# A change to a kernel

A Trainium2 kernel in raw Bass. Each change is traced through the code before it is run; then its result is given, and at the end why.

## The inputs

From the reference program:

~~~python
kernel_name = 'mk_recurrent_d2_jaxref_r8_15bdc5'
~~~

The reference program's inputs, by name, type and shape:

~~~text
L0_attn_x: float32 [2, 1024, 256]
L0_attn_time_maa_x: float32 [1, 1, 256]
L0_attn_time_maa_w: float32 [1, 1, 256]
L0_attn_time_maa_k: float32 [1, 1, 256]
L0_attn_time_maa_v: float32 [1, 1, 256]
L0_attn_time_maa_r: float32 [1, 1, 256]
L0_attn_time_maa_g: float32 [1, 1, 256]
L0_attn_time_maa_w1: float32 [256, 160]
L0_attn_time_maa_w2: float32 [5, 32, 256]
L0_attn_time_decay: float32 [1, 1, 256]
L0_attn_time_decay_w1: float32 [256, 64]
L0_attn_time_decay_w2: float32 [64, 256]
L0_attn_time_faaaa: float32 [4, 64]
L0_attn_W_r: float32 [256, 256]
L0_attn_W_k: float32 [256, 256]
L0_attn_W_v: float32 [256, 256]
L0_attn_W_g: float32 [256, 256]
L0_attn_W_o: float32 [256, 256]
L0_attn_ln_gamma: float32 [256]
L0_attn_ln_beta: float32 [256]
L0_ffn_w_gate: float32 [256, 1024]
L0_ffn_w_up: float32 [256, 1024]
L0_ffn_w_down: float32 [1024, 256]
L1_attn_w_in: float32 [1024, 256]
L1_attn_w_param: float32 [1032, 256]
L1_attn_w_out: float32 [256, 512]
L1_ffn_w_gate: float32 [1024, 256]
L1_ffn_w_up: float32 [1024, 256]
L1_ffn_w_down: float32 [256, 1024]
~~~

## The kernel

This version passes the check below. Parts that the changes do not touch are left out, as marked.

~~~python
from contextlib import ExitStack
import concourse.bass as bass
from concourse import mybir
F32 = mybir.dt.float32
BF16 = mybir.dt.bfloat16
I8 = mybir.dt.int8
ALU = mybir.AluOpType
ACT = mybir.ActivationFunctionType
AX = mybir.AxisListType
P = 128
TOKENS, BATCH, C = 2048, 2, 256
T = 256
NT = TOKENS // T
NQ = T // P
CH = C // P
HEADS, HD = 4, 64
DMIX, NMIX, DDEC = 32, 5, 64
HID = 1024
# ... lines 19 to 30 left out
FILLS = [["xT", "mix_w", "dw", "k", "L0", "k0T", "p3g", "F0"],
         ["p0g", "mix_k", "p1g", "mix_g", "L1", "kv", "p3u", "yT"],
         ["p0u", "mix_r", "p1u", "r", "g", "p2g", "Y0", "s0"],
         ["a", "mix_v", "w", "v", "p2u", "Y1"],
         ["xT1", "csum", "C1", "bt0", "sc1", "ys1", "n1u", "n3u"],
         ["dt", "B0", "res0", "bt1", "sc3", "n0g", "n2g", "s1"],
         ["X0", "B1", "res1", "sc0", "st", "n0u", "n2u", "F1"],
         ["X1", "C0", "csT", "sc2", "ys0", "n1g", "n3g"]]
BANKS = len(FILLS)
RING = BANKS // 2
BANK = {n: b for b, names in enumerate(FILLS) for n in names}
NTH = {n: i + 1 for names in FILLS for i, n in enumerate(names)}
PER = [len(names) for names in FILLS]
LAST_FILLS = ["xT1", "dt", "X0", "X1", "csum", "B0", "B1", "C0", "C1", "n0g", "n0u", "n1g", "n1u", "res0", "res1",
# ... lines 45 to 54 stand in the diff
class Tile:
    def __init__(self, reg, off=0, first=False, last=False):
        self.reg, self.off, self.first, self.last = reg, off, first, last
    def count(self, per, n):
        return n + per * self.off if self.reg is None else self.reg * per + (n + per * self.off)
    def place(self, name):
        if self.last:
            i = LAST_FILLS.index(name)
            return i % BANKS, FILLED_BEFORE[i % BANKS] + i // BANKS + 1
        if self.first:
            return FIRST[name]
        b = BANK[name]
        return b, self.count(PER[b], NTH[name] + EXTRA[b])
    def at(self):
        return self.off if self.reg is None else self.reg + self.off
    def next(self):
        return Tile(self.reg, self.off + 1)
def build_block(nc, A):
    with ExitStack() as ctx:
        def sb(name, shape, dt=F32):
            return ctx.enter_context(nc.sbuf_tensor(name, shape, dt))
        def sem(name):
            return ctx.enter_context(nc.semaphore(name))
        W = {n: sb("sb_" + n, list(A[n].shape)) for n in A
             if n not in ("x", "out", "cs_dram", "x_dram", "w_mix2b", "w_dec2")}
        low = sb("sb_mix2b_dec2", [P, C])
        W["w_mix2b"], W["w_dec2"] = low[0:DMIX, :], low[DDEC:P, :]
        vec = W["vecs"]
# ... lines 83 to 85 left out
        before = sb("before", [P, P])
        head_reset = sb("head_reset", [P, NQ * SH])
        keep = sb("keep", [P, NT + 1])
        half_neg = sb("half_neg", [P, 8])
# ... lines 90 to 112 left out
        head_var = sb("head_var", [P, NQ * HEADS])
# ... lines 114 to 132 left out
        chunk_dec = sb("chunk_dec", [P, SCH])
        sp = [sb(f"sp{i}", [P, NQ * SH]) for i in range(4)]
        S1 = sb("S1", [P, SCH, SD])
        gate = sb("gate", [P, SH // 2, T])
        thB = [sb(f"thB{i}", [P, 512]) for i in range(2)]
        thFB = sb("thFB", [P, NQ * C])
        hidB = sb("hidB", [P, 8, T])
        Xnat = gate[:, :, :].rearrange("p a b -> p (a b)").rearrange("p (q n) -> p q n", q=NQ)
        Brow, Xrow = (hidB[:, 4 * i:4 * i + 4, :].rearrange("p a b -> p (a b)").rearrange(
            "p (q c d) -> p q c d", q=NQ, c=SCH) for i in range(2))
        xn1 = habs[:, 0:2, :]
        psum = ctx.enter_context(nc.psum_tensor("psum", [P, BANKS, 512], F32))
        def ps(t, name):
            return psum[:, t.place(name)[0], :]
        lev_pair = psum[:, BANK["L0"]:BANK["L0"] + 2, :]
        filled = [sem(f"filled{b}") for b in range(BANKS)]
        freed = [sem(f"freed{b}") for b in range(BANKS)]
        loads = {g: sem("loads_" + g) for g in ("vecs", "ffn0", "mix", "proj", "down0", "ssd", "ffn1")}
        x_loaded = sem("x_loaded")
        const_ready = sem("const_ready")
        masks_ready = sem("masks_ready")
        pool_step = sem("pool_step")
        act_step = sem("act_step")
        dve_step = sem("dve_step")
        passed = sem("passed")
        carry_ready = sem("carry_ready")
        xn_ready = sem("xn_ready")
        xn1_ready = sem("xn1_ready")
        xxx_ready = sem("xxx_ready")
        a_ready = sem("a_ready")
        mix_ready = sem("mix_ready")
        g_tanh = sem("g_tanh")
        lev_ready = sem("lev_ready")
        lev_done = sem("lev_done")
        lev_taken = sem("lev_taken")
# ... lines 168 to 220 left out
        def wait_freed(eng, t, name):
            b, n = t.place(name)
            eng.wait_ge(freed[b], n + 1)
        def free(ins, t, name):
            ins.then_inc(freed[t.place(name)[0]], 1)
        def flat(t):
            return t[:, :, :].rearrange("p a b -> p (a b)")
        def block_decay(s):
            return dec[:, BLOCKS[s]:BLOCKS[s] + CH * T // s]
        cs_dram, x_dram = A["cs_dram"], A["x_dram"]
        def rounds(eng, one):
            one(Tile(None, 0, first=True), None)
            with eng.Fori(1, NT) as it:
                one(Tile(it), Tile(it, -1))
            one(None, Tile(None, NT - 1, last=True))
        @block.sync
        def _(sp_):
            def load(names, group):
# ... lines 239 to 244 stand in the diff
                sp_.wait_ge(s, value)
                sp_.sem_inc(passed, 1)
            def one(a, b, last=False):
                if a:
                    wait(xn_ready, a.count(1, 1))
                    sp_.dma_start(X[:, :, :], tokens("x", a.at() * T if last else a.next().at() * T)).then_inc(x_loaded, 16)
                    wait(x1_saved, a.count(1, 1))
                    if b:
                        wait(xn1_ready, b.count(1, 1))
                    sp_.dma_start(x1[:, :, :], tokens("x", a.at() * T)).then_inc(x1_loaded, 16)
                if b:
                    wait_freed(sp_, b, "X1")
                    sp_.sem_inc(passed, 1)
                    wait(X_rows, b.count(16, 16))
                    sp_.dma_start(x_dram.rearrange("(q p n) -> p q n", q=NQ, p=P), Xnat).then_inc(X_stored, 16)
                    wait_freed(sp_, b, "csum")
                    sp_.sem_inc(passed, 1)
                    wait(cs_loaded, b.count(64, 16))
                    sp_.dma_start(cs_dram.rearrange("(q p h) -> p q h", q=NQ, p=P), cs_nat[:, :, :]).then_inc(cs_stored, 16)
                    wait(cs_stored, b.count(16, 32))
                    sp_.dma_start(cs16[:, :], cs_dram.rearrange("(c p) -> c p", p=P)).then_inc(cs_loaded, 16)
                    sp_.dma_start(flat(cs_row), cs_dram.partition_broadcast(P)).then_inc(cs_loaded, 16)
                    n = SEQ_T * SH
                    for q in range(NQ):
                        sp_.dma_start(cs_half[64 * q:64 * q + 64, :],
                                      cs_dram[q * n:(q + 1) * n].partition_broadcast(64)).then_inc(cs_loaded, 16)
                    wait(X_stored, b.count(16, 32))
                    sp_.dma_start(Xrow.rearrange("p q c d -> p (q c) d"),
                                  x_dram.rearrange("(c p d) -> p c d", p=P, d=SD)).then_inc(X_rows, 16)
                    wait(out_ready, b.count(1, 2))
                    sp_.dma_start(tokens("out", b.at() * T), thFB[:, :].rearrange("p (q c) -> p q c", q=NQ)).then_inc(
                        out_stored, 16)
            for s in (X_rows, X_stored, cs_stored, cs_loaded, out_stored):
                sp_.sem_inc(s, 16)
            for s in (x1_saved, out_ready):
# ... lines 280 to 288 stand in the diff
            one(Tile(None, 0, first=True), None)
            with sp_.Fori(1, NT - 1) as it:
                one(Tile(it), Tile(it, -1))
            one(Tile(None, NT - 1), Tile(None, NT - 2), last=True)
            one(None, Tile(None, NT - 1, last=True))
            sp_.wait_ge(out_stored, 16 * (NT + 1))
        @block.gpsimd
        def _(pool):
            steps = Steps(pool, pool_step)
            def did(ins):
                steps.did(ins)
                steps.after()
            g = nc.gpsimd
            did(g.memset(ident[:, :], 0.0))
            did(g.affine_select(out=ident[:, :], in_=ident[:, :], compare_op=ALU.not_equal, fill=1.0, base=0,
                                pattern=[[-1, P]], channel_multiplier=1))
            did(g.memset(half_neg[:, :], -0.5))
            g.memset(rstd[:, :], 1.0).then_inc(const_ready, 1)
            def rsqrt(count, out=rstd, var=var_eps, n=NQ):
                pool.wait_ge(var_ready, count)
                g.tensor_tensor(out[:, :], var[:, :], half_neg[:, 0:n], ALU.pow).then_inc(rstd_ready, 1)
            pool.wait_ge(const_ready, 2)
# ... lines 311 to 336 left out
            def one(a, b):
                if b:
                    pool.wait_ge(cs_loaded, b.count(64, 80))
                    pool.sem_inc(passed, 1)
                    g.affine_select(out=cs_row[:, :, :], in_=cs_row[:, :, :], compare_op=ALU.is_ge, fill=NEG, base=0,
                                    pattern=[[0, NQ * SCH], [1, P]], channel_multiplier=-1).then_inc(cs_masked, 1)
                if a:
                    rsqrt(a.count(3, 2))
                if b:
                    pool.wait_ge(cs_half_exp, b.count(1, 1))
                    wait_freed(pool, b, "C1")
                    g.tensor_tensor(cs_half[:, :], cs_half[:, :], BC[:, 1, :, :].rearrange("p t h -> p (t h)"),
                                    ALU.mult).then_inc(Cdec_ready, 1)
                if a:
                    rsqrt(a.count(3, 3), head_rstd, head_var, NQ * HEADS)
                    rsqrt(a.count(3, 4))
                steps.restart()
            rounds(pool, one)
        @block.scalar
        def _(act):
            steps = Steps(act, act_step)
            a_ = nc.scalar
            def ffn_tanh(t, name, buf, ready, made=None):
# ... lines 360 to 362 left out
                a_.activation(buf[:, :], ps(t, name + "g")[:, :], ACT.Tanh, scale=0.5).then_inc(ready, 1)
            def ffn_abs(t, n):
                wait_freed(act, t, f"p{n}u")
                if n >= 2:
                    act.wait_ge(beats_ready, t.count(1, 1))
                i = 2 * (n % 2)
                a_.activation(habs[:, i:i + 2, :], hid[:, 2 * n:2 * n + 2, :], ACT.Abs).then_inc(abs_ready, 1)
            def copy(t, dst, name, parts):
                wait_filled(act, t, name)
                free(a_.activation(dst, ps(t, name)[:, :].rearrange("p (h t) -> p h t", h=parts), ACT.Identity), t, name)
            def bc(t, name, which, pair):
                wait_filled(act, t, name)
                src = ps(t, name)[:, :].rearrange("p (m s t) -> p m s t", m=2, s=NQ)
                for par in range(2):
                    for s in range(NQ):
                        cols = BC[64 * s:64 * s + 64, which, :, :].rearrange("p t (m e) -> p e m t", e=2)
                        ins = a_.activation(cols[:, par, 2 * pair:2 * pair + 2, :],
                                            src[64 * par:64 * par + 64, :, s, :], ACT.Identity)
                free(ins, t, name)
            def x_copy(t, q):
                act.wait_ge(X_stored, t.count(16, 16))
                wait_filled(act, t, f"X{q}")
                free(a_.activation(Xnat[:, q, :], ps(t, f"X{q}")[:, :], ACT.Identity), t, f"X{q}")
            def xnT_copy(t):
                wait_filled(act, t, "xT")
                free(a_.activation(xnT[:, :, 1:T + 1], ps(t, "xT")[:, :].rearrange("p (h t) -> p h t", h=CH),
                                   ACT.Identity), t, "xT")
            def one(a, b):
                def res_tanhs(n):
                    wait_filled(act, b, f"res{n}")
                    a_.activation(gate[:, 2 * n:2 * n + 2, :].rearrange("p a b -> p (a b)"), ps(b, f"res{n}")[:, :],
                                  ACT.Tanh, scale=0.5).then_inc(res_tanh, 1)
                def L_exps(s):
                    act.wait_ge(cs_masked, b.count(1, 1))
                    for n in range(s * SCH, (s + 1) * SCH):
                        ins = a_.activation(cs_row[:, n, :], cs_row[:, n, :], ACT.Exp, bias=cs_col[:, n:n + 1])
                    ins.then_inc(L_exp, 1)
                def rank_tanh():
                    wait_filled(act, a, "a")
                    a_.activation(aT[:, :], ps(a, "a")[:, 0:T], ACT.Tanh).then_inc(a_ready, 1)
                    free(a_.activation(aT4, ps(a, "a")[0:DMIX, T:2 * T], ACT.Tanh), a, "a")
                def x1_kept():
                    act.wait_ge(x1_ready, b.count(1, 1))
                    act.wait_ge(out_ready, b.count(1, 1))
                    a_.activation(flat(x1_prev), flat(x1), ACT.Identity).then_inc(x1_saved, 1)
                def softplus():
                    wait_filled(act, b, "dt")
                    steps.did(a_.activation(sp[0][:, :], ps(b, "dt")[:, 0:NQ * SH], ACT.Abs))
                    steps.after()
                    steps.did(a_.activation(sp[1][:, :], sp[0][:, :], ACT.Exp, scale=-1.0))
                    steps.after()
                    a_.activation(sp[2][:, :], sp[1][:, :], ACT.Ln, bias=1.0).then_inc(soft_ready, 1)
                def decay_tanh():
                    wait_filled(act, a, "dw")
                    free(a_.activation(decT, ps(a, "dw")[DDEC:P, 0:T], ACT.Tanh), a, "dw")
                def decay_exp():
                    wait_filled(act, a, "w")
                    for h in range(CH):
                        ins = a_.activation(dec[:, h * T:(h + 1) * T], ps(a, "w")[:, h * T:(h + 1) * T], ACT.Exp,
                                            bias=vec[:, 2 * VEC["decay"] + h:2 * VEC["decay"] + h + 1])
                    free(ins, a, "w")
                def block_decays():
                    act.wait_ge(sums_ready, a.count(1, 1))
                    a_.activation(dec[:, :], dec[:, :], ACT.Exp, scale=-1.0).then_inc(dec_ready, 1)
                def receptances():
                    wait_filled(act, a, "r")
                    a_.activation(flat(rT), ps(a, "r")[:, :], ACT.Identity)
                    for h in range(CH):
                        u0 = 2 * VEC["bonus"] + h
                        ins = a_.activation(rU[:, h, :], ps(a, "r")[:, h * T:(h + 1) * T], ACT.Identity,
                                            scale=vec[:, u0:u0 + 1])
                    free(ins, a, "r")
                def gate_tanh():
                    wait_filled(act, a, "g")
                    a_.activation(flat(gT), ps(a, "g")[:, :], ACT.Tanh, scale=0.5).then_inc(g_tanh, 1)
                def sums_exp():
                    act.wait_ge(cs_loaded, b.count(64, 80))
                    steps.did(a_.activation(chunk_dec[:, :], cs_half[:, :].rearrange("p (c w) -> p c w", w=P)[:, :, P - 1],
                                            ACT.Exp))
                    steps.after()
                    a_.activation(cs_half[:, :], cs_half[:, :], ACT.Exp).then_inc(cs_half_exp, 1)
                def others():
                    wait_filled(act, a, "L0")
                    wait_filled(act, a, "L1")
                    for e in range(2):
                        free(a_.activation(other[:, e, :, :].rearrange("p g x -> p (g x)"), lev_pair[0:64, e, 0:CH * NQ * 64],
                                           ACT.Identity), a, f"L{e}")
                def end_exp():
                    act.wait_ge(end_arg, b.count(1, 1))
                    a_.activation(to_end[:, :], to_end[:, :], ACT.Exp).then_inc(to_end_ready, 1)
                def squares():
                    act.wait_ge(yc_ready, a.count(1, 1))
                    a_.activation(flat(ysq), flat(yc), ACT.Square).then_inc(ysq_ready, 1)
                def ffn_tanh_0():
                    wait_filled(act, a, "F0")
                    a_.activation(thF[:, :], ps(a, "F0")[:, :], ACT.Tanh, scale=0.25).then_inc(thF_ready, 1)
                def out_scaled():
                    wait_filled(act, a, "yT")
                    for h in range(CH):
                        g0, b0 = 2 * VEC["gamma"] + h, 2 * VEC["beta"] + h
                        ins = a_.activation(ynT[:, h, :], ps(a, "yT")[:, h * T:(h + 1) * T], ACT.Identity,
                                            scale=vec[:, g0:g0 + 1], bias=vec[:, b0:b0 + 1])
                    free(ins, a, "yT")
# ... lines 466 to 468 left out
                def ffn_tanh_1():
                    act.wait_ge(out_stored, b.count(16, 16))
                    wait_filled(act, b, "F1")
                    a_.activation(thFB[:, :], ps(b, "F1")[:, :], ACT.Tanh, scale=0.25).then_inc(thFB_ready, 1)
                if a and b:
# ... lines 474 to 479 left out
                    ffn_abs(a, 0)
# ... lines 481 to 485 left out
                    ffn_abs(a, 1)
                    block_decays()
                    receptances()
# ... lines 489 to 493 left out
                    gate_tanh()
# ... lines 495 to 505 left out
                    copy(a, y[:, :, :], "Y0", NQ)
                    ffn_abs(a, 2)
                    ffn_abs(a, 3)
# ... lines 509 to 511 left out
                    ffn_tanh_0()
                    out_scaled()
                    ffn_tanh(b, "n2", thB[0], thB_ready, "n0")
                    ffn_tanh(b, "n3", thB[1], thB_ready, "n1")
                    next_copied()
                    ffn_tanh_1()
                elif a:
                    rank_tanh()
                    ffn_tanh(a, "p0", th[0], th_ready)
                    decay_tanh()
                    ffn_tanh(a, "p1", th[1], th_ready)
                    ffn_abs(a, 0)
                    decay_exp()
                    copy(a, kT[:, :, :], "k", CH)
                    block_decays()
                    receptances()
                    copy(a, v[:, :, :], "v", NQ)
                    ffn_abs(a, 1)
                    gate_tanh()
                    ffn_tanh(a, "p2", th[0], th_ready, "p0")
                    ffn_tanh(a, "p3", th[1], th_ready, "p1")
                    ffn_abs(a, 2)
                    others()
                    ffn_abs(a, 3)
                    copy(a, k0n[:, :, :], "k0T", NQ)
                    copy(a, y[:, :, :], "Y0", NQ)
                    squares()
                    ffn_tanh_0()
                    out_scaled()
                    next_copied()
                else:
                    copy(b, xn1T[:, :, :], "xT1", CH)
                    x1_kept()
                    softplus()
                    x_copy(b, 0)
                    x_copy(b, 1)
                    bc(b, "B0", 0, 0)
                    bc(b, "B1", 0, 1)
                    bc(b, "C0", 1, 0)
                    bc(b, "C1", 1, 1)
                    ffn_tanh(b, "n0", thB[0], thB_ready)
                    ffn_tanh(b, "n1", thB[1], thB_ready)
                    act.wait_ge(X_stored, b.count(16, 32))
                    res_tanhs(0)
                    res_tanhs(1)
                    sums_exp()
                    end_exp()
                    L_exps(0)
                    L_exps(1)
                    ffn_tanh(b, "n2", thB[0], thB_ready, "n0")
# ... lines 562 to 569 stand in the diff
        def _(dve):
            steps = Steps(dve, dve_step)
            did, after = steps.did, steps.after
            d = nc.vector
            for t in (flat(xnT), own[:, :, :, :].rearrange("p a b c -> p (a b c)"), S[:, :, :, :].rearrange("p a b c -> p (a b c)")):
                did(d.memset(t, 0.0))
            for t in (head_reset[:, :], keep[:, :]):
                did(d.memset(t, 1.0))
            after()
            for t in (head_reset[:, :].rearrange("p (a b) -> p a b", b=SH)[:, :, 0:1],
                      keep[:, 0:NT].rearrange("p (a b) -> p a b", b=NT // BATCH)[:, :, 0:1]):
                did(d.memset(t, 0.0))
            after()
            dve.sem_inc(const_ready, 1)
# ... lines 584 to 600 left out
            dve.wait_ge(const_ready, 2)
# ... lines 602 to 604 left out
            dve.wait_ge(loads["vecs"], 16)
# ... lines 606 to 616 left out
            def hidden_p(t, n):
                hidden(t, f"p{n}", n, th[n % 2], th_ready, hid)
            def hidden_n(t, n):
                hidden(t, f"n{n}", n, thB[n % 2], thB_ready, hid if t.last else hidB)
            def mix_scaled(t, f):
                wait_filled(dve, t, "mix_" + f)
                for h in range(CH):
                    ins = d.scalar_tensor_tensor(out=mixed[f][:, h, :], in0=ps(t, "mix_" + f)[:, h * T:(h + 1) * T],
                                                 scalar=vcol("maa_" + f, h), in1=dxT[:, h, :],
                                                 op0=ALU.add, op1=ALU.mult)
                    if h == 0:
                        did(ins)
                free(ins, t, "mix_" + f)
            def mix_add(t, f):
                wait_freed(dve, t, "mix_" + f)
                d.tensor_tensor(mixed[f][:, :, :], mixed[f][:, :, :], xnT[:, :, 1:T + 1],
                                ALU.add).then_inc(mix_ready, 1)
# ... lines 634 to 658 left out
            def level_step(t, n):
                dve.wait_ge(lev_done, t.count(6, n + 1))
                if n == 0:
                    dve.sem_inc(passed, 1)
                    taken = did(d.copy_predicated(own[:, :, :, :].rearrange("p e g x -> p e (g x)"),
                                                  same[:, :].rearrange("p (e x) -> p e x", e=2), lev_pair[:, :, 0:256]))
                for ins in level_update(t, LEVELS[n]):
                    did(ins)
                if n == 0:
                    after(taken)
                level_take(n, 256 if n == 0 else 0).then_inc(lev_ready, 1)
            def last_update(t):
                wait_filled(dve, t, "L0")
                wait_filled(dve, t, "L1")
# ... lines 673 to 675 left out
            def sparse_compare(t, m, i):
                if i == 0:
                    dve.wait_ge(abs_ready, t.count(4, 2 * m + 2))
                first, count = (0, 3, 5)[i], 3 - i
                did(d.tensor_tensor(beats[:, first:first + count, :], habs[:, i:i + 1, :].to_broadcast([P, count, T]),
# ... lines 681 to 686 left out
            def sparse_sums():
                did(d.tensor_tensor(wins[:, 0:2, :], b3[:, :, 0, :], b3[:, :, 1, :], ALU.add))
                did(d.tensor_tensor(wins[:, 2:4, :], beats[:, 1:3, :], beats[:, 3:5, :], ALU.add))
# ... lines 690 to 694 left out
            def sparse_count():
                sparse_sums()
# ... lines 697 to 706 left out
            def differences(t):
                wait_freed(dve, t, "xT")
# ... lines 709 to 716 left out
            def one(a, b):
# ... lines 718 to 724 left out
                def next_stats():
                    dve.wait_ge(x_loaded, a.count(16, 32))
                    norm_stats(X)
# ... lines 728 to 731 left out
                def gate_0():
                    dve.wait_ge(g_tanh, a.count(1, 1))
                    free(d.scalar_tensor_tensor(out=flat(gT), in0=flat(gT), scalar=1.0, in1=ps(a, "g")[:, :],
                                                op0=ALU.add, op1=ALU.mult), a, "g")
                def states_0():
                    wait_filled(dve, a, "kv")
                    kv = ps(a, "kv")[:, :].rearrange("p (q h c) -> p q h c", q=NQ, h=CH)
                    for q in range(NQ):
                        if q:
                            after()
                        for h in range(CH):
                            whole = BLOCKS[128] + h * NQ + q
                            for par in range(2):
                                r, cols = slice(64 * par, 64 * par + 64), slice(64 * par, 64 * par + 64)
                                ins = d.scalar_tensor_tensor(out=S[r, q + 1, h, cols], in0=S[r, q, h, cols],
                                                             scalar=dec[r, whole:whole + 1], in1=kv[r, q, h, cols],
# ... lines 748 to 750 left out
                    free(ins, a, "kv")
                y3, yc3, ysq3 = (flat(t).rearrange("p (n d) -> p n d", d=HD) for t in (y, yc, ysq))
                def centred():
                    wait_freed(dve, a, "Y0")
                    wait_filled(dve, a, "Y1")
                    free(d.tensor_tensor(flat(y), flat(y), ps(a, "Y1"), ALU.add), a, "Y1")
                    wait_freed(dve, a, "Y1")
# ... lines 758 to 763 left out
                def variances():
# ... lines 765 to 767 left out
                    d.tensor_scalar(head_var[:, :], gsum[:, :], 1.0 / HD, GN_EPS, ALU.mult, ALU.add).then_inc(var_ready, 1)
# ... lines 769 to 776 left out
                def out_gated():
                    wait_freed(dve, a, "yT")
                    d.tensor_tensor(flat(ygT), flat(ynT), flat(gT), ALU.mult).then_inc(yg_ready, 1)
                def residual_0():
                    wait_filled(dve, a, "s0")
                    wait_freed(dve, a, "F0")
                    free(d.tensor_tensor(thF[:, :], thF[:, :], ps(a, "s0")[:, :], ALU.mult), a, "s0")
                    wait_freed(dve, a, "s0")
# ... lines 785 to 858 left out
                if a and b:
                    state_kept()
                    hidden_p(a, 0)
                    mix_scaled(a, "w")
                    mix_add(a, "w")
                    mix_scaled(a, "k")
                    prefixes()
                    mix_scaled(a, "r")
                    mix_add(a, "k")
                    mix_scaled(a, "v")
                    mix_add(a, "r")
                    hidden_p(a, 1)
                    sums()
                    mix_add(a, "v")
                    decay_sums(a)
                    mix_scaled(a, "g")
                    mix_add(a, "g")
                    dve.wait_ge(dec_ready, a.count(1, 1))
                    level_step(a, 0)
                    next_stats()
                    level_step(a, 1)
                    sparse_compare(a, 0, 0)
                    level_step(a, 2)
                    sparse_compare(a, 0, 1)
                    sparse_compare(a, 0, 2)
                    level_step(a, 3)
                    sparse_sums()
                    level_step(a, 4)
                    sparse_rest()
                    level_step(a, 5)
                    gate_0()
# ... lines 890 to 894 left out
                    hidden_p(a, 2)
# ... lines 896 to 898 left out
                    hidden_p(a, 3)
# ... lines 900 to 904 left out
                    sparse_select(1)
                    centred()
                    hidden_n(b, 0)
                    variances()
                    hidden_n(b, 1)
                    out_normed()
                    next_normed()
                    ffn_gate_0()
                    out_gated()
                    hidden_n(b, 2)
                    residual_0()
                    hidden_n(b, 3)
                    normed_1()
                    differences(a.next())
# ... lines 919 to 937 stand in the diff
                    sparse_compare(a, 0, 0)
                    level_step(a, 1)
# ... lines 940 to 960 stand in the diff
                    next_normed()
                    ffn_gate_0()
                    out_gated()
                    residual_0()
                    differences(a.next())
                    normed_1()
                else:
                    prefixes()
                    sums()
                    hidden_n(b, 0)
                    hidden_n(b, 1)
                    res_gate(0)
                    res_gate(1)
                    end_args()
                    B_decayed()
# ... lines 976 to 983 left out
            differences(Tile(None, 0, first=True))
            rounds(dve, one)
        @block.tensor
        def _(pe):
# ... lines 988 to 1004 left out
            def packed(n, width):
                return lambda h, c, w: W[n][:, h * width + c:h * width + c + w]
            def halves_of(t):
                return lambda h: t[:, h, :]
            def hidden_pair(t, name, w, pair, x):
                weights_first(t, name, packed(w, HID), CH, [2 * pair * P, (2 * pair + 1) * P], x)
            def project_p(t, n, suffix):
                hidden_pair(t, f"p{n}{suffix}", {"g": "f_gate", "u": "f_up"}[suffix], n, lambda h: xnT[:, h, 1:T + 1])
            def ffn_p(t, n):
                project_p(t, n, "g")
                project_p(t, n, "u")
# ... lines 1016 to 1018 left out
            def ffn_down(t, name, w, units):
                project(t, name, [(q * C, P, [units[:, m, q * P:(q + 1) * P] for m in range(8)],
                                   [W[w][:, m * C:(m + 1) * C] for m in range(8)]) for q in range(NQ)])
# ... lines 1022 to 1031 left out
            def mix_four(t):
                for f in "wkrv":
                    open_bank(t, "mix_" + f)
                for h in range(CH):
                    for f in "wkrv":
                        r = slice(32 * FEAT[f], 32 * FEAT[f] + 32)
                        ins = t_.matmul(ps(t, "mix_" + f)[:, h * T:(h + 1) * T], W["w_mix2a"][r, h * P:(h + 1) * P],
# ... lines 1039 to 1041 left out
            def mix_g(t):
                project(t, "mix_g", [(h * T, P, [W["w_mix2b"][:, h * P:(h + 1) * P]], [aT4]) for h in range(CH)])
            def proj(t, f):
                i = "rkvgo".index(f)
                weights_first(t, f, lambda h, c, w: W["w_rkvgo"][:, i * 2 * C + h * C + c:i * 2 * C + h * C + c + w],
# ... lines 1047 to 1058 left out
            def level_first(t):
                open_bank(t, "L0")
                open_bank(t, "L1")
# ... lines 1062 to 1079 left out
            def y_products(t):
                open_bank(t, "Y0")
                open_bank(t, "Y1")
                for q in range(NQ):
                    for h in range(CH):
                        n = q * C + h * P
                        t_.matmul(ps(t, "Y1")[:, n:n + P], rT[:, h, q * P:(q + 1) * P], S[:, q, h, :],
                                  start=(n == 0), stop=False, skip_group_check=True)
                lo, hi = slice(0, 64), slice(64, P)
                for q in range(NQ):
                    for hd in range(HEADS):
                        e, g, c = hd % 2, (hd // 2) * NQ + q, slice(hd * HD, hd * HD + HD)
                        out = slice(q * C + hd * HD, q * C + hd * HD + HD)
                        t_.matmul(ps(t, "Y0")[lo, out], own[lo, e, g, :], v[lo, q, c], start=True, stop=True,
                                  skip_group_check=True)
                        last_1 = t_.matmul(ps(t, "Y1")[hi, out], own[hi, e, g, :], v[hi, q, c], start=False, stop=True,
                                           skip_group_check=True)
                        last_0 = t_.matmul(ps(t, "Y0")[hi, out], other[:, e, g, :], v[lo, q, c], start=True, stop=True,
                                           skip_group_check=True)
                close_bank(last_0, t, "Y0")
                close_bank(last_1, t, "Y1")
            def tokens_first(w, width, q, col):
                return (col, P, [xn1T[:, h, q * P:(q + 1) * P] for h in range(CH)],
                        [W[w][:, h * width:(h + 1) * width] for h in range(CH)])
# ... lines 1104 to 1138 left out
                            ins[s] = t_.matmul(y_out(t, s, c, par), S1[r, c, :], cd[:, par, :], start=False, stop=True,
                                               skip_group_check=True)
                for s in range(NQ):
                    close_bank(ins[s], t, f"ys{s}")
            def loaded(first, group, count):
                if first:
                    pe.wait_ge(loads[group], 16 * count)
            def one(a, b):
                first_a, first_b = not b, a and b and (a.reg is not None)
                def rank_mix():
                    pe.wait_ge(xxx_ready, a.count(1, 1))
                    loaded(first_a, "mix", 3)
                    w1 = packed("w_mix1", NMIX * DMIX)
                    project(a, "a", [(0, P, [w1(h, 0, P) for h in range(CH)], [xxxT[:, h, :] for h in range(CH)]),
# ... lines 1153 to 1159 stand in the diff
                    mix_four(a)
                def decay_in():
                    loaded(first_a, "proj", 3)
                    pe.wait_ge(mix_ready, a.count(5, 1))
                    project(a, "dw", [(0, DDEC, [W["w_dec1"][:, h * DDEC:(h + 1) * DDEC] for h in range(CH)],
                                       [mixed["w"][:, h, :] for h in range(CH)])], first_row=DDEC)
                def decay_out():
                    wait_freed(pe, a, "dw")
                    project(a, "w", [(h * T, P, [W["w_dec2"][:, h * P:(h + 1) * P]], [decT]) for h in range(CH)])
# ... lines 1169 to 1177 stand in the diff
                    pe.wait_ge(mix_ready, a.count(5, 4))
                    project(a, "v", [(q * C, P, [mixed["v"][:, h, q * P:(q + 1) * P] for h in range(CH)],
                                      [W["w_rkvgo"][:, 4 * C + h * C:4 * C + (h + 1) * C] for h in range(CH)])
                                     for q in range(NQ)])
                def gate_in():
                    pe.wait_ge(mix_ready, a.count(5, 5))
                    proj(a, "g")
                def first_levels():
                    wait_freed(pe, a, "k")
                    wait_freed(pe, a, "r")
                    level_first(a)
                def keys_turned():
                    pe.wait_ge(k0_ready, a.count(1, 1))
                    open_bank(a, "k0T")
# ... lines 1192 to 1196 left out
                def chunk_states():
# ... lines 1198 to 1200 left out
                    project(a, "kv", [(q * C + h * P, P, [k0n[:, q, h * P:(h + 1) * P]], [v[:, q, h * P:(h + 1) * P]])
                                      for q in range(NQ) for h in range(CH)])
                def outputs():
                    wait_freed(pe, a, "kv")
                    wait_freed(pe, a, "L0")
                    wait_freed(pe, a, "L1")
                    pe.wait_ge(q0_ready, a.count(1, 1))
                    y_products(a)
                def down_0():
                    loaded(first_a, "down0", 1)
                    pe.wait_ge(sparse_ready, a.count(2, 2))
                    ffn_down(a, "F0", "f_down", hid)
                def out_turned():
                    pe.wait_ge(yn_ready, a.count(1, 1))
                    transposes(a, "yT", y)
                def out_0():
                    pe.wait_ge(yg_ready, a.count(1, 1))
                    project(a, "s0", [(q * C, P, [ygT[:, h, q * P:(q + 1) * P] for h in range(CH)],
                                       [W["w_rkvgo"][:, 8 * C + h * C:8 * C + (h + 1) * C] for h in range(CH)])
                                      for q in range(NQ)])
                def next_turned():
                    pe.wait_ge(xn_ready, a.count(1, 2))
                    transposes(a.next(), "xT", xn)
# ... lines 1224 to 1226 left out
                def steps_and_X0():
                    loaded(first_b, "ssd", 6)
# ... lines 1229 to 1271 left out
                def across():
# ... lines 1273 to 1276 left out
                    loaded(first_b, "ffn1", 3)
                def out_1():
                    wait_freed(pe, b, "ys0")
                    wait_freed(pe, b, "ys1")
                    project(b, "s1", [(q * C, P, [gate[:, m, q * P:(q + 1) * P] for m in range(SH // 2)],
                                       [W["w_sout"][:, m * C:(m + 1) * C] for m in range(SH // 2)])
                                      for q in range(NQ)])
                if a and b:
                    gates_0()
                    turned_1()
                    rank_mix()
                    steps_and_X0()
                    mixes()
                    X1()
                    decay_in()
                    ffn_p(a, 1)
# ... lines 1293 to 1298 stand in the diff
                    ssd_proj(b, "B0", "w_B", 0)
                    ssd_proj(b, "B1", "w_B", 1)
                    level(a, 1)
                    ssd_proj(b, "C0", "w_C", 0)
                    level(a, 2)
                    ssd_proj(b, "C1", "w_C", 1)
                    level(a, 3)
                    gate_in()
                    level(a, 4)
                    ssd_proj(b, "res0", "w_res", 0)
                    level(a, 5)
                    ssd_proj(b, "res1", "w_res", 1)
                    level_last(a)
                    project_p(a, 2, "g")
# ... lines 1313 to 1315 left out
                    project_p(a, 2, "u")
                    chunk_states()
                    project_p(a, 3, "g")
                    scores(0)
                    project_p(a, 3, "u")
                    scores(1)
                    states()
                    outputs()
                    within()
                    across()
                    ffn_n(b, 0)
                    ffn_n(b, 1)
                    down_0()
                    out_turned()
                    ffn_n(b, 2)
                    out_0()
                    ffn_n(b, 3)
                    next_turned()
# ... lines 1334 to 1342 stand in the diff
                    keys()
# ... lines 1344 to 1350 stand in the diff
                    project_p(a, 2, "u")
                    level(a, 3)
                    project_p(a, 3, "g")
# ... lines 1354 to 1359 stand in the diff
                    outputs()
                    down_0()
                    out_turned()
                    out_0()
                    next_turned()
                else:
                    turned_1()
                    steps_and_X0()
                    X1()
                    carries()
                    for name, w in (("B", "w_B"), ("C", "w_C")):
                        for half in range(2):
                            ssd_proj(b, f"{name}{half}", w, half)
                    ffn_n(b, 0)
# ... lines 1374 to 1389 left out
            pe.wait_ge(const_ready, 2)
            pe.wait_ge(xn_ready, 1)
            transposes(Tile(None, 0, first=True), "xT", xn)
            rounds(pe, one)
# ... lines 1394 to 1397 left out
def _layout(np, v):
    pre = "L0_attn_"
    vecs = np.stack([v[pre + n].reshape(C) for n in
                     ("time_maa_x", "time_maa_w", "time_maa_k", "time_maa_v", "time_maa_r", "time_maa_g",
                      "time_decay", "time_faaaa", "ln_gamma", "ln_beta")])
    out = {"x": v[pre + "x"].reshape(TOKENS, C),
           "vecs": vecs.reshape(len(VEC), CH, P).transpose(2, 0, 1).reshape(P, len(VEC) * CH),
# ... lines 1405 to 1410 left out
    def units(w):
        return w.reshape(C, 2, P, 4).transpose(0, 1, 3, 2).reshape(C, HID)
    out["f_gate"] = _tiles(np, units(v["L0_ffn_w_gate"]))
    out["f_up"] = _tiles(np, units(v["L0_ffn_w_up"]))
# ... lines 1415 to 1442 left out
~~~

## The check

Each version is built for the chip and then run in the instruction-level simulator with its race detector on. The run must end, and the outputs must be finite and agree with the reference within bounds. A version can fail by a data race, a semaphore race, a deadlock, NaN or inf, wrong values, a read of memory that it has not written, or a refusal by the build. The simulator fills memory that was never written with NaN and refuses most reads of bytes that still belong to an earlier tile. The race detector takes semaphore waits and drains, with what follows from them, as order. Queue order serves between TensorE's matmuls and transposes, except in the row-tile case below; on another engine it does not order a compute instruction's write after an earlier compute instruction's read, whatever the distance. It also counts as data races, when nothing orders them, two engines on one PSUM bank and 32-partition quadrant, reads included; two matmuls from different row tiles of one tiling mode into one bank and quadrant; and two Pool instructions in which different Q7 cores both read or both write the same 16 partitions, the cores being counted from each operand's start partition. A wait on an engine's compute instruction covers its earlier compute instructions. Most reads of SBUF or PSUM bytes last written under another tensor's name are refused, padding included.

## Change 1, to the kernel above

~~~diff
--- before.py
+++ after.py
@@ -45,10 +45,10 @@
               "csT", "bt0", "bt1", "sc0", "sc2", "sc1", "sc3", "n2g", "n2u", "st", "n3g", "n3u", "ys0", "ys1", "F1",
               "s1"]
 FIRST_FILLS = [["xT", "mix_w", "dw", "k", "L0", "k0T", "F0"],
-               ["mix_k", "mix_g", "L1", "kv", "yT"],
+               ["mix_k", "L1", "kv", "yT"],
                ["mix_r", "r", "g", "Y0", "s0"],
                ["a", "mix_v", "w", "v", "Y1"],
-               ["p0g", "p2g"], ["p0u", "p2u"], ["p1g", "p3g"], ["p1u", "p3u"]]
+               ["p0g", "mix_g", "p2g"], ["p0u", "p2u"], ["p1g", "p3g"], ["p1u", "p3u"]]
 FIRST = {n: (b, i + 1) for b, names in enumerate(FIRST_FILLS) for i, n in enumerate(names)}
 EXTRA = [len(names) - (PER[b] if b < RING else 0) for b, names in enumerate(FIRST_FILLS)]
 FILLED_BEFORE = [EXTRA[b] + (NT * PER[b] + (b == BANK["xT"]) if b < RING else (NT - 1) * PER[b]) for b in range(BANKS)]
@@ -239,6 +239,10 @@
                 for n in names:
                     dst = W[n] if n in ("w_mix2b", "w_dec2") else W[n][:, :]
                     sp_.dma_start(dst, A[n]).then_inc(loads[group], 16)
+            def ffn_units(first, end, group):
+                for n in ("f_gate", "f_up"):
+                    sp_.dma_start(W[n].rearrange("p (h c) -> p h c", h=CH)[:, :, first:end],
+                                  A[n].rearrange("p (h c) -> p h c", h=CH)[:, :, first:end]).then_inc(loads[group], 16)
             def tokens(name, first):
                 return A[name][bass.ds(first, T), :].rearrange("(q p) c -> p q c", p=P)
             def wait(s, value):
@@ -280,9 +284,10 @@
                 sp_.sem_inc(s, 1)
             sp_.dma_start(X[:, :, :], tokens("x", 0)).then_inc(x_loaded, 16)
             load(["vecs"], "vecs")
+            ffn_units(0, 2 * P, "ffn0")
             load(["w_mix1", "w_mix2a", "w_mix2b"], "mix")
-            load(["f_gate", "f_up"], "ffn0")
             load(["w_dec1", "w_dec2", "w_rkvgo"], "proj")
+            ffn_units(2 * P, HID, "ffn0")
             load(["f_down"], "down0")
             load(["w_dt", "w_X", "w_B", "w_C", "w_res", "w_sout"], "ssd")
             load(["n_gate", "n_up", "n_down"], "ffn1")
@@ -562,8 +567,9 @@
                     ffn_tanh(b, "n3", thB[1], thB_ready, "n1")
                     ffn_tanh_1()
                 steps.restart()
+            act.wait_ge(const_ready, 2)
+            a_.activation(head_var[:, :], half_neg[:, :], ACT.Identity)
             act.wait_ge(loads["vecs"], 16)
-            act.wait_ge(const_ready, 2)
             xnT_copy(Tile(None, 0, first=True))
             rounds(act, one)
         @block.vector
@@ -919,19 +925,17 @@
                     result()
                 elif a:
                     state_kept()
-                    hidden_p(a, 0)
                     mix_scaled(a, "w")
                     mix_add(a, "w")
                     mix_scaled(a, "k")
                     mix_add(a, "k")
+                    hidden_p(a, 0)
                     mix_scaled(a, "r")
                     mix_add(a, "r")
                     mix_scaled(a, "v")
                     mix_add(a, "v")
                     decay_sums(a)
                     hidden_p(a, 1)
-                    mix_scaled(a, "g")
-                    mix_add(a, "g")
                     dve.wait_ge(masks_ready, 1)
                     dve.wait_ge(dec_ready, a.count(1, 1))
                     level_step(a, 0)
@@ -940,21 +944,21 @@
                     sparse_compare(a, 0, 1)
                     sparse_compare(a, 0, 2)
                     level_step(a, 2)
-                    gate_0()
-                    sparse_sums()
+                    mix_scaled(a, "g")
+                    mix_add(a, "g")
                     level_step(a, 3)
                     hidden_p(a, 2)
                     level_step(a, 4)
+                    sparse_sums()
+                    hidden_p(a, 3)
+                    level_step(a, 5)
                     sparse_rest()
-                    level_step(a, 5)
-                    hidden_p(a, 3)
                     last_update(a)
                     sparse_select(0)
                     compare(1)
                     states_0()
                     sparse_count()
                     sparse_select(1)
-                    next_stats()
                     centred()
                     variances()
                     out_normed()
@@ -1153,7 +1157,6 @@
                                      (T, DMIX, [w1(h, P, DMIX) for h in range(CH)], [xxxT[:, h, :] for h in range(CH)])])
                 def gates_0():
                     wait_freed(pe, a, "xT")
-                    loaded(first_a, "ffn0", 2)
                     ffn_p(a, 0)
                 def mixes():
                     pe.wait_ge(a_ready, a.count(1, 1))
@@ -1169,9 +1172,10 @@
                 def keys():
                     pe.wait_ge(mix_ready, a.count(5, 2))
                     proj(a, "k")
-                def receptances():
+                def gate_mix():
                     wait_freed(pe, a, "a")
                     mix_g(a)
+                def receptances():
                     pe.wait_ge(mix_ready, a.count(5, 3))
                     proj(a, "r")
                 def values():
@@ -1293,6 +1297,7 @@
                     carries()
                     decay_out()
                     keys()
+                    gate_mix()
                     receptances()
                     values()
                     first_levels()
@@ -1334,9 +1339,13 @@
                     out_1()
                     ffn_1(b, hidB)
                 elif a:
+                    wait_freed(pe, a, "xT")
+                    pe.wait_ge(loads["ffn0"], 32)
+                    project_p(a, 0, "g")
                     rank_mix()
-                    gates_0()
+                    project_p(a, 0, "u")
                     mixes()
+                    pe.wait_ge(loads["ffn0"], 64)
                     ffn_p(a, 1)
                     decay_in()
                     decay_out()
@@ -1344,7 +1353,7 @@
                     receptances()
                     values()
                     first_levels()
-                    gate_in()
+                    gate_mix()
                     level(a, 1)
                     project_p(a, 2, "g")
                     level(a, 2)
@@ -1354,6 +1363,7 @@
                     level(a, 4)
                     project_p(a, 3, "u")
                     level(a, 5)
+                    gate_in()
                     level_last(a)
                     keys_turned()
                     chunk_states()
~~~

### Trace

1. The diff, hunk by hunk.
- FIRST_FILLS: `mix_g` leaves bank 1 and becomes fill 2 of bank 4. EXTRA and FILLED_BEFORE for banks 1 and 4 follow.
- Sync helper: `ffn_units` loads a column range of `f_gate` and `f_up`, +16 each on `loads["ffn0"]`.
- Load order: units 0..255, then mix, proj, then units 256..1023, all under the one semaphore `ffn0`.
- ACT preamble: `head_var` written from `half_neg` after `const_ready` 2.
- DVE first tile, top: `hidden_p(a, 0)` moves later; the `mix_g` pair leaves.
- DVE first tile, middle: the `mix_g` pair comes after `level_step(a, 2)`; `sparse_sums`, `hidden_p(a, 3)` and `level_step(a, 5)` move; `gate_0()` and `next_stats()` are removed.
- PE `gates_0`: the ffn0 wait is removed.
- PE: `receptances` is split into `gate_mix` and `receptances`.
- PE steady branch: `gate_mix()` before `receptances()`.
- PE first tile: waits for ffn0 at 32 and 64; p0g, rank_mix, p0u; `gate_mix` after `first_levels`; `gate_in` after `level(a, 5)`.

2. Bank arithmetic. Bank 1 has four names against PER 8, so EXTRA is -4 (was -3). Bank 4 has three names, EXTRA 3 (was 2). For tile 1, bank 1's `mix_k` is fill 8+2-4 = 6; the first tile used 4 and tile 1's `p0g` is 5. For tile 1, bank 4's `xT1` is PER*0-based: `b` is tile 0 there and is placed through `Tile(it, -1)`, giving 1+3 = 4, after three first fills. The recount closes for both banks, and FILLED_BEFORE reads the same EXTRA.

3. Bank 4 in the first tile. PE fills p0g, then `mix_g` in `gate_mix`, then p2g. DVE runs `hidden_p(a, 0)`, then `mix_scaled(a, "g")`, then `hidden_p(a, 2)`. Can `gate_mix` wait on something behind itself? `hidden_p(a, 0)` needs p0g, p0u and the tanh, all ahead of `gate_mix`. `mix_scaled(a, "g")` follows `level_step(a, 2)`, which needs PE's level 2 products or earlier, and PE issued `gate_mix` before `level(a, 1)`. No cycle. `mix_add(a, "g")` is still the fifth `mix_ready`, met by `gate_in` at 5. The move closes.

4. ACT preamble. `half_neg` is [P, 8] and `head_var` is [P, NQ*HEADS] = [P, 8], so shapes agree. `half_neg` is written by `did(g.memset(half_neg[:, :], -0.5))`, which waits for itself before Pool's `const_ready` increment, and `act.wait_ge(const_ready, 2)` orders the read. DVE's later write of `head_var` in `variances` comes after waits on later ACT work such as `wait_freed(dve, a, "Y0")`, and a wait on an engine's compute instruction covers its earlier compute instructions. Closed.

5. The new loads. With CH = 2, a [P, 2*HID] tensor seen as `p (h c)` has c = 1024. The first pair covers c 0..255, the second 256..1023: everything once. `hidden_pair` for pair 0 reads columns from 0 and P, width P, which is 0..255. PE's p0 therefore needs exactly the first pair; pair 1 needs 256..511, behind the wait for 64. Ranges are correct.

6. Is the wait for 32 sound? The Sync queue issues four DMAs with `.then_inc(loads[group], 16)` on `loads["ffn0"]`: f_gate part 1, f_up part 1, then after six other loads f_gate part 2, f_up part 2. No Sync wait stands between the pairs; `load` and `ffn_units` contain only `dma_start`. PE does `pe.wait_ge(loads["ffn0"], 32)`. The possible total is 64. The value 32 is meant to be the first two, yet increments of the third and fourth can also produce it.

7. Does queue order save it? The Trainium skill's DMA page states that completion is not FIFO per issuing engine, that nothing orders DMAs across the 16 engines, and that two DMAs in flight sharing one semaphore can let a wait pass before the earlier has landed. For HWDGE, with k engines, 16 - k of the increment is also written at once. The six intervening loads make an overtake unlikely in time but establish no order. The pair-2 increments are thus unordered with the wait for 32: different increments can meet it. Columns 0..255 read by p0g could also be unwritten.

8. Did the passing code contain such a partial wait? The printed old first-tile gate was `loaded(first_a, "ffn0", 2)`, which is 32 out of 32, the full total. `mix` 3, `proj` 3, `down0` 1, `ssd` 6 and `ffn1` 3 are each the group's total. `cs_loaded` 80 covers the initial 16 plus four DMAs, with `wait(cs_loaded, ...)` before the next batch. Every printed wait there takes a full batch; the new 32 is the first that does not. The suspicion stands.

9. The wait for 64 takes the full total and is sound. It precedes `ffn_p(a, 1)`, so p1, p2 and p3 are covered. The steady branch calls `gates_0` without the wait, later on the same queue. Closed.

10. Removed `gate_0()`. It held `free(..., a, "g")`. The whole first-tile DVE branch is printed and nothing else in it calls `gate_0`; `gate_tanh` on ACT only increments `g_tanh`. Bank 2 in the first tile is mix_r, r, g, Y0, s0. `centred` does `wait_freed(dve, a, "Y0")`: n = 4, value 5. Frees are mix_r, r and Y0 on top of the starting 1, so 4 at most. Even before that, Y0's `open_bank` needs the bank freed of `g`; its body is left out. DVE cannot pass `centred`.

11. Removed `next_stats()`. It was the first tile's second `var_ready` producer; Pool does `rsqrt(a.count(3, 2))` and then 3 and 4. With it gone, `variances` supplies count 2 and Pool's wait for 3 is not met by it. This is a second way to a stop, in the same region.

12. Which comes first? The wait for 32 sits at the very head of PE's first-tile work, while the loads are in flight. The missing frees bite only at `outputs` and `centred`, much later. The race needs no particular schedule to be unordered; the hang is certain if the run gets there. Remaining `gate_mix` placement in the steady branch repeats the old sequence exactly: `wait_freed` on `a`, `mix_g`, then the `mix_ready` 3 wait.

13. Weighing. Two faults: an ambiguous wait on `loads["ffn0"]` reached early, and missing `gate_0`/`next_stats` producing a hang later in the first tile. The forecast is that the semaphore race is reported first, with deadlock as the alternative if the checker lets the partial DMA wait through.

Verdict before the run: it fails with a semaphore race (chance of passing: 2 in 100).

### Result

The version failed with a semaphore race.

~~~text
SemaphoreRace: PE (I-1396) waits for semaphore $117 loads_ffn0 >= 32, which can be met by SP (I-61) (incremented it to 16), SP (I-62) (incremented it to 32) and also by SP (I-69) (incremented it to 48), SP (I-70) (incremented it to 64): on hardware the wait may pass after either.
~~~

## Trying a fix

Steps 6 and 7 found it: PE's `loads_ffn0 >= 32` admits SP I-69 and I-70 beside I-61 and I-62. The later pair needs its own semaphore. Steps 10 and 11's lost calls return; `mix_g` and `gate_tanh` are reordered against cycles that step 3 missed.

~~~diff
--- before.py
+++ after.py
@@ -148,5 +148,5 @@
         filled = [sem(f"filled{b}") for b in range(BANKS)]
         freed = [sem(f"freed{b}") for b in range(BANKS)]
-        loads = {g: sem("loads_" + g) for g in ("vecs", "ffn0", "mix", "proj", "down0", "ssd", "ffn1")}
+        loads = {g: sem("loads_" + g) for g in ("vecs", "ffn0", "ffn0_rest", "mix", "proj", "down0", "ssd", "ffn1")}
         x_loaded = sem("x_loaded")
         const_ready = sem("const_ready")
@@ -288,5 +288,5 @@
             load(["w_mix1", "w_mix2a", "w_mix2b"], "mix")
             load(["w_dec1", "w_dec2", "w_rkvgo"], "proj")
-            ffn_units(2 * P, HID, "ffn0")
+            ffn_units(2 * P, HID, "ffn0_rest")
             load(["f_down"], "down0")
             load(["w_dt", "w_X", "w_B", "w_C", "w_res", "w_sout"], "ssd")
@@ -533,7 +533,7 @@
                     copy(a, v[:, :, :], "v", NQ)
                     ffn_abs(a, 1)
-                    gate_tanh()
                     ffn_tanh(a, "p2", th[0], th_ready, "p0")
                     ffn_tanh(a, "p3", th[1], th_ready, "p1")
+                    gate_tanh()
                     ffn_abs(a, 2)
                     others()
@@ -942,9 +942,9 @@
                     sparse_compare(a, 0, 0)
                     level_step(a, 1)
+                    mix_scaled(a, "g")
+                    mix_add(a, "g")
                     sparse_compare(a, 0, 1)
                     sparse_compare(a, 0, 2)
                     level_step(a, 2)
-                    mix_scaled(a, "g")
-                    mix_add(a, "g")
                     level_step(a, 3)
                     hidden_p(a, 2)
@@ -954,4 +954,5 @@
                     level_step(a, 5)
                     sparse_rest()
+                    gate_0()
                     last_update(a)
                     sparse_select(0)
@@ -960,4 +961,5 @@
                     sparse_count()
                     sparse_select(1)
+                    next_stats()
                     centred()
                     variances()
@@ -1346,5 +1348,5 @@
                     project_p(a, 0, "u")
                     mixes()
-                    pe.wait_ge(loads["ffn0"], 64)
+                    pe.wait_ge(loads["ffn0_rest"], 32)
                     ffn_p(a, 1)
                     decay_in()
~~~

Each `ffn0` wait now counts its whole group. `mix_g` is freed after level 1, before `p2g` needs bank 4 and ahead of level 2. `gate_tanh` follows p3, so `hidden_p(a, 2)` no longer waits behind `g`, which PE makes after level 5. `gate_0` and `next_stats` restore the fourth free and a `var_ready` count. The risk is an order in left-out DVE bodies that the moved calls relied on; passing is likely. Chance of passing: 77 in 100.

The patched version passed the check.

The pass confirms that separate semaphores end the ambiguous wait; the patched version was not run on a chip. It cures the fault and keeps the split loads. `gate_tanh()` gives up its place before p2 and p3. No run tested the `gate_0()`, `next_stats()`, `mix_g` or `gate_tanh()` hunks alone. The two cycles rest partly on left-out bodies, such as those of `open_bank`, `hidden` and `level`, which the try does not say.

## Why change 1 failed

The Trainium skill's DMA page gives the rule: DMAs in flight that share a semaphore may fill a partial count in any mix. Before the change the first tile's wait took the group's full total, with two loads in all, so no other increment could meet it.

A chip could be harmed. The page says a DMA's engines finish independently and completion is not FIFO per issuing engine. Engines ahead in their work can post increments for the second pair while another still owes those of the first, so `project_p(a, 0, "g")` may read `f_gate` columns that have not landed. The six loads in between do not forbid it (not run).

The trace in hindsight. Steps 6 and 7 decided it, and both hold. Step 13 is likely short in counting two faults, because step 3 closes too early. It sees that PE issues `gate_mix()` before `level(a, 1)`, but not that `project_p(a, 2, "g")`, the next fill of bank 4, stands before `level(a, 2)`. DVE frees `mix_g` only after `level_step(a, 2)`. If `open_bank` waits for the earlier fill to be freed, and `level(a, 2)` makes the third `lev_done` of the tile, as the count of 6 suggests, PE and DVE wait for each other.

Step 3 also never asks whether the moved `gate_in` can block. In the first tile ACT runs `gate_tanh()`, which waits for `g`, before `ffn_tanh(a, "p2", ...)`. PE fills `g` only after `level(a, 5)`, and DVE runs `hidden_p(a, 2)` before `level_step(a, 4)`. If `hidden` waits for its tanh and `level(a, 5)` for `level_step(a, 4)`, as is likely, the three engines wait in a ring before `outputs` and `centred` are reached.

Steps 10 and 11 name further faults that the failing run did not report. The wait on `Y0` asks for 5 and at most 4 can arrive, given a starting 1 in `freed` that is set in left-out lines but implied by `n + 1`. Step 11 rests on the left-out body of `norm_stats` and its neighbours. The patched version restores both calls and reorders both likely rings; its pass fits these readings, but no run showed any of these hangs by itself.

To carry over. When a change splits a group of DMA loads so that compute can start on the first part, check that each wait takes the full total of its semaphore, or that the later DMAs' increments are ordered after the wait or after the increments that it counts. Issue order on the Sync queue, even with other loads in between, does not say which transfers filled a partial count.
